# A change to a kernel

A Trainium2 kernel in Tile. Each change is traced through the code before it is run; then its result is given, and at the end why.

## The kernel

This version passes the check below. Parts that the changes do not touch are left out, as marked.

~~~python
from contextlib import ExitStack
from itertools import chain
import concourse.bass as bass
import concourse.tile as tile
from concourse import mybir
from concourse.bass import ds, ts
from concourse.masks import make_identity
from concourse._compat import with_exitstack
FP = mybir.dt.float32
BF = mybir.dt.bfloat16
F16 = mybir.dt.float16
I32 = mybir.dt.int32
U8 = mybir.dt.uint8
AF = mybir.ActivationFunctionType
ALU = mybir.AluOpType
AX = mybir.AxisListType
ET = mybir.EngineType
PSUM = bass.MemoryType.PSUM
DRAM = bass.MemoryType.DRAM
P = 128
D = 128
DE = 64
H = 8
EPS = 1e-5
SLOPE = 0.2
SUPER = 8
WIN = 42
QUAD = 4
UNIT = (2, 3, 4)
RING = 70
RROWS = 16
UNIT_TILES = 14
LANES = 8
QBLOCKS = 10
TABS = 3
OUT = 128
STR = 5
DIG = 10
PIECE = 100
ROW = 2 * D + 1
MARK = 2048.0
MAGIC = float(3 << 22)
NGRP = 4
AHEAD_GRP = 6
NB = 4
FIRST = 1
BEHIND = 3
AHEAD = 115
LEAD = 4
SURE = 3.75
CHUNKS = ((95, 7), (73, 7), (68, 6), (57, 5), (46, 4), (37, 3), (27, 3))
BECAUSE = "worked out within these bounds on the chip"
def _ceil(a, b):
    return -(-a // b)
def interleave(*jobs):
    jobs = [[g, max(n, 1), 0] for g, n in jobs]
    while jobs:
        job = min(jobs, key=lambda j: (j[2] + 0.5) / j[1])
        try:
            next(job[0])
            job[2] += 1
        except StopIteration:
            jobs.remove(job)
def some_steps(job, n):
    for _ in range(n):
        next(job, None)
        yield
class Later:
    def __init__(self):
        self.now = 0
        self.todo = {}
    def after(self, steps, job):
        self.todo.setdefault(self.now + steps, []).append(job)
    def step(self):
        self.now += 1
        for job in self.todo.pop(self.now, []):
            job()
    def rest(self):
        while self.todo:
            self.step()
            yield
@with_exitstack
def kernel_body(ctx: ExitStack, tc: tile.TileContext, n_edges, x, src, dst, ea, w_nv, w_qt, w_kt,
                    w_et, a1, a2, rows, cols, b2, out):
    nc = tc.nc
    NP = x.shape[0]
    NTN = NP // P
    NT = src.shape[1]
    NG = NT // SUPER
    NBIN = DIG * DIG
    assert NTN <= NBIN <= OUT and 2 * 5 * DIG <= NBIN and NG <= 512 and NP >= WIN
    chunks = []
    g0 = 0
    whole = sum(n for n, _ in CHUNKS)
    for i, (n, _) in enumerate(CHUNKS):
        n = NG - g0 if i == len(CHUNKS) - 1 else max(1, round(NG * n / whole))
        chunks.append((g0, n))
        g0 += n
    NC = len(chunks)
    means = [(min((g0 + n) * SUPER * P, n_edges) - g0 * SUPER * P) / NTN for g0, n in chunks]
    tiles_of = []
    for c in reversed(range(NC)):
        mean = sum(means[c:])
        needed = mean + SURE * mean ** 0.5 - P * sum(tiles_of)
        tiles_of.insert(0, max(_ceil(int(needed) + 1, P), CHUNKS[c][1]))
    chunks = [(g0, n, t, NTN * t) for (g0, n), t in zip(chunks, tiles_of)]
    unit_of = [max(u for u in UNIT if u == UNIT[0] or u * t <= UNIT_TILES) for t in tiles_of]
    units_in = [_ceil(NTN, u) for u in unit_of]
    sizes = [max(t for _, _, _, t in chunks[c::TABS]) * P for c in range(TABS)]
    assert all(chunks[c][3] * P == sizes[c] for c in range(TABS)) and all(u in UNIT for u in unit_of)
    base_of = [sum(sizes[:c % TABS]) for c in range(NC)]
    most_cols = max(n for _, n, _, _ in chunks) * SUPER
    spare = sum(sizes)
    assert all((n * SUPER) % (8 * STR) in (0, *range(LANES, 8 * STR)) for _, n, _, _ in chunks)
    from_slot = []
    carried = 0
    for c in range(TABS):
        mean = means[c] + carried
        carried = max(0, mean - tiles_of[c] * P)
        from_slot.append(min(tiles_of[c] * P, 8 * int((mean - SURE * mean ** 0.5) / 8)))
        assert 0 <= tiles_of[c] * P - from_slot[c] <= 2 * P
    room = [from_slot[c] if c < TABS else tiles_of[c] * P for c in range(NC)]
    most_tiles = max(u * t for u, t in zip(unit_of, tiles_of))
    NU = max(units_in)
    def quads_of(ct, nb):
        apart = [(s * ct + a, s * ct + min(a + QUAD, ct)) for s in range(nb) for a in range(0, ct, QUAD)]
        whole = [(a, min(a + QUAD, nb * ct)) for a in range(0, nb * ct, QUAD)]
        return apart if len(apart) == len(whole) else whole
    units = []
    start = 0
    for c, (_, _, ct, _) in enumerate(chunks):
# ... lines 132 to 137 left out
        for u in range(units_in[c]):
            nb = min(un, NTN - u * un)
            units.append({"c": c, "u": u, "b": u * un, "nb": nb, "ct": ct, "n": nb * ct, "quads": quads_of(ct, nb),
                          "nq": nq, "lag": lag, "start": start})
            start += nq
    first_unit = [sum(units_in[:c]) for c in range(NC)]
    const = ctx.enter_context(tc.tile_pool(name="const", bufs=1))
    keep = ctx.enter_context(tc.tile_pool(name="keep", bufs=1))
    dram = ctx.enter_context(tc.tile_pool(name="dram", bufs=1, space=DRAM))
    hn_tab = dram.tile([NP, D], FP, name="hn_tab")
    q_tab = dram.tile([NP, 3 * D], BF, name="q_tab")
    kv_tab = dram.tile([NP, 6 * D], BF, name="kv_tab")
    off_d = dram.tile([NT, P], U8, name="off_d")
    pl_d = dram.tile([4 * most_tiles, P], U8, name="pl_d")
    qrow_d = dram.tile([P, NT], I32, name="qrow_d")
    flag_d = dram.tile([P, NT], FP, name="flag_d")
    tab = dram.tile([spare + 8 * STR * P, ROW], FP, name="tab")
    late = ctx.enter_context(tc.tile_pool(name="late", bufs=1))
# ... lines 156 to 159 left out
    def wait_for(ins, other, reason):
        tc.add_manual_dep(ins, other.name, mybir.DependencyInfo(mybir.DependencyClass.Sync, mybir.DependencyReason.DATA),
                          reason=reason)
    def clear_ends(c):
        size = chunks[c][2] * P
        k = size - from_slot[c]
        for b in range(NTN if k > 0 else 0):
            at = base_of[c] + (b + 1) * size
            i = nc.sync.dma_start(out=tab[at - k:at, :].rearrange("(p j) r -> p (j r)", j=2), in_=blank[0:k // 2, :])
            for other in chain(*sent[:c]):
                tc.declare_no_dep(i.ins, other, reason="edges of the chunks before take no slot that is zeroed")
            ends_of[c].append(i.ins)
            yield
    ident = const.tile([P, P], FP, name="ident")
    make_identity(nc, ident)
    ident_b = const.tile([P, P], BF, name="ident_b")
    nc.vector.tensor_copy(ident_b, ident)
    minus_b = const.tile([P, P], BF, name="minus_b")
    nc.vector.tensor_scalar(minus_b, ident, -1.0, None, op0=ALU.mult)
    ones = const.tile([P, P], FP, name="ones")
    nc.vector.memset(ones, 1.0)
    scratch = ExitStack()
    once = scratch.enter_context(tc.tile_pool(name="once", bufs=1))
    first = once.tile([P, P], FP, name="first")
    nc.gpsimd.memset(first, 1.0)
    nc.gpsimd.affine_select(out=first, in_=first, compare_op=ALU.is_gt, fill=0.0, base=0,
                            pattern=[[1, P]], channel_multiplier=-1)
    nc.vector.scalar_tensor_tensor(first, ident, MARK, first, op0=ALU.mult, op1=ALU.add)
    first_b = const.tile([P, P], F16, name="first_b")
    nc.vector.tensor_copy(first_b, first)
    rest_b = const.tile([P, P], F16, name="rest_b")
    nc.vector.tensor_sub(rest_b, ones, first)
    def iota(name, n, base, step, mult, kind=FP, p=P, pattern=None):
        i = once.tile([p, n], I32, name=name + "_i")
        nc.gpsimd.iota(i, pattern=pattern or [[step, n]], base=base, channel_multiplier=mult)
        f = const.tile([p, n], kind, name=name)
        nc.vector.tensor_copy(f, i)
        return f
    slot_of = [iota(f"slot_of{c}", ct, 0, 1, ct) for c, (_, _, ct, _) in enumerate(chunks)]
    filled = [late.tile([P, NTN], FP, name=f"filled{c}") for c in range(3)]
    carry = [late.tile([P, NTN], FP, name=f"carry{c}") for c in range(2)]
    hole = late.tile([P, 8], FP, name="hole")
    hole_i = late.tile([P, 8], I32, name="hole_i")
    zeros = late.tile([P, ROW], FP, name="zeros")
    nc.vector.memset(zeros, 0.0)
    shift_of = [late.tile([P, 1], FP, name=f"shift_of{c}") for c in range(2)]
    iota_f = iota("iota_f", P, 1, 1, 0)
    bins_f = iota("bins_f", NBIN, 0, 1, 0)
    bins_b = const.tile([P, NBIN, STR], BF, name="bins_b")
    nc.vector.tensor_copy(bins_b, bins_f.unsqueeze(2).to_broadcast([P, NBIN, STR]))
    edge_f = iota("edge_f", 8 * STR, 0, P, 1)
    part1 = iota("part1", 1, 1, 0, 1)
    row_f = iota("row_f", 1, 0, 0, 1, p=STR * DIG)
    tens_f = iota("tens_f", DIG, 0, STR, 0, p=STR * DIG)
    rows_in = const.tile([STR * DIG, DIG], FP, name="rows_in")
    nc.vector.tensor_scalar(tens_f, tens_f, row_f, None, op0=ALU.subtract)
    nc.vector.tensor_scalar(rows_in, tens_f, 0.0, None, op0=ALU.is_le)
    nc.vector.scalar_tensor_tensor(rows_in, tens_f, -float(STR), rows_in, op0=ALU.is_gt, op1=ALU.mult)
    same = const.tile([STR * DIG, STR], FP, name="same")
    first_row = once.tile([STR * DIG, 1], FP, name="first_row")
# ... lines 220 to 222 left out
    third = const.tile([P, 1], FP, name="third")
# ... lines 224 to 228 left out
    a2_sb = const.tile([P, 32], FP, name="a2_sb")
    nc.vector.memset(a2_sb, 0.0)
    nc.scalar.dma_start(out=a2_sb[:, :H], in_=a2)
    b2_col = const.tile([P, 1], FP, name="b2_col")
# ... lines 233 to 236 left out
    w_ea = const.tile([P, 2, D], FP, name="w_ea")
    pools = [ctx.enter_context(tc.tile_pool(name="count", bufs=2)), ctx.enter_context(tc.tile_pool(name="plan", bufs=1)),
             ctx.enter_context(tc.tile_pool(name="ps_c", bufs=1, space=PSUM))]
    beside = []
    def pools_of(c):
        return beside if c == 1 else pools
    ps_t = ctx.enter_context(tc.tile_pool(name="ps_t", bufs=1, space=PSUM))
    t_bank = ps_t.tile([P, 512], FP, name="t_bank")
    with tc.tile_pool(name="bias_row", bufs=1) as bp:
        b2_row = bp.tile([1, 4, 32], FP, name="b2_row")
# ... lines 247 to 254 left out
    beta3 = const.tile([3, D], BF, name="beta3")
# ... lines 256 to 258 left out
    place1 = keep.tile([P, NT], U8, name="place1")
    block = keep.tile([P, NT], U8, name="block")
    base_i = keep.tile([1, NG], I32, name="base_i")
    trips = keep.tile([1, NC + 1], I32, name="trips")
    left = keep.tile([P, 1], FP, name="left")
    nc.vector.memset(left, 0.0)
    t_end = n_edges // P
    live = keep.tile([P, NT - t_end + 1], FP, name="live")
    slots = {}
    bounds = {}
    def index(c):
        g0, n, _, _ = chunks[c]
        t0, m = g0 * SUPER, n * SUPER
        raw_src, raw_dst = (xp.tile([P, most_cols], I32, name=name)[:, :m] for name in ("raw_src", "raw_dst"))
# ... lines 273 to 275 left out
        whole, f, offset = (xp.tile([P, most_cols + STR], FP, name=name)[:, :m] for name in ("whole", "f", "offset"))
# ... lines 277 to 284 left out
        head = xp.tile([1, NG], FP, name="head")
# ... lines 286 to 293 left out
        nc.vector.scalar_tensor_tensor(raw_src, f, float(P), whole, op0=ALU.mult, op1=ALU.add)
        inside = xp.tile([P, most_cols + STR], FP, name="whole")[:, :m]
# ... lines 296 to 298 left out
        nc.vector.scalar_tensor_tensor(inside, offset, float(WIN), inside, op0=ALU.is_lt, op1=ALU.mult)
# ... lines 300 to 309 left out
        for k, at in enumerate(range(0, m, QUAD * P)):
# ... lines 311 to 315 left out
            off_t = xp.tile([P, QUAD, P], U8, name=f"off_t{k % 2}")
# ... lines 317 to 325 left out
    def index_steps(c):
        return 12 + 2 * _ceil(chunks[c][1] * SUPER, QUAD * P)
    def whole_run():
        if t_end < NT:
            e_i = xp.tile([P, NT - t_end], I32, name="e_i")
            nc.gpsimd.iota(e_i, pattern=[[P, NT - t_end]], base=t_end * P, channel_multiplier=1)
            nc.vector.tensor_scalar(live[:, :NT - t_end], e_i, float(n_edges), None, op0=ALU.is_lt)
        bound_i = xp.tile([1, NG], I32, name="bound_i")
        nc.gpsimd.iota(bound_i, pattern=[[AHEAD, NG]], base=FIRST * NB * P - BEHIND * AHEAD - WIN, channel_multiplier=0)
        bounds["all"] = xp.tile([1, NG], FP, name="bound")
        nc.vector.tensor_scalar(bounds["all"], bound_i, float(NP - WIN), None, op0=ALU.min)
# ... lines 337 to 339 left out
    def count(c):
        g0, n, _, _ = chunks[c]
        cp, ip, ps_c = pools_of(c)
        hist = ps_c.tile([P, 512], FP, name="run")
# ... lines 344 to 348 left out
        for p0 in range(first_tile, last_tile, piece):
            w = min(piece, last_tile - p0)
            deep = ip.tile([P, piece], FP, name="f" if c == 0 else "deep")
            nc.vector.tensor_scalar(deep[:, :w], block[:, p0:p0 + w], 0.5, 1.0 / DIG, op0=ALU.add, op1=ALU.mult)
            nc.vector.tensor_scalar(deep[:, :w], deep[:, :w], -0.5, None, op0=ALU.add)
            nc.vector.tensor_scalar(deep[:, :w], deep[:, :w], MAGIC, None, op0=ALU.add)
            hi = cp.tile([P, piece], BF, name="hi")
# ... lines 356 to 358 left out
            lo = ip.tile([P, piece], BF, name="lo")
            if w % STR:
                nc.vector.memset(lo[:, w:], -1.0)
            nc.vector.scalar_tensor_tensor(lo[:, :w], hi[:, :w], -float(DIG), block[:, p0:p0 + w],
                                           op0=ALU.mult, op1=ALU.add)
            for t0 in range(0, w, wide):
                groups = _ceil(min(wide, w - t0), STR)
                if c == 0:
                    both = [xp.tile([P, wide * DIG], F16, name=f"one{i}_{t0 // wide % 2}") for i in range(2)]
                else:
                    one = cp.tile([P, NBIN, STR], F16, name="one").rearrange("p a b -> p (a b)")
                    both = [one[:, i * wide * DIG:(i + 1) * wide * DIG] for i in range(2)]
                two = []
                for v, o in zip((hi, lo), both):
                    o = o.rearrange("p (g b k) -> p g b k", b=DIG, k=STR)
                    nc.vector.tensor_tensor(
                        o[:, :groups], v[:, t0:t0 + groups * STR].rearrange("p (g k) -> p g k", k=STR).unsqueeze(2)
                        .to_broadcast([P, groups, DIG, STR]),
                        bins_b[:, :DIG, :].unsqueeze(1).to_broadcast([P, groups, DIG, STR]), op=ALU.is_equal)
                    two.append(o)
                yield
                for g in range(groups):
# ... lines 381 to 384 left out
        below[c] = so = pools_of(c)[1].tile([STR * DIG, STR + 1, DIG], FP, name="below")
        nc.vector.memset(so[:, 0, :], 0.0)
        nc.vector.tensor_mul(so[:, 1:, :], hist[:STR * DIG, :STR * DIG].rearrange("p (k b) -> p k b", k=STR),
                             same.unsqueeze(2).to_broadcast([STR * DIG, STR, DIG]))
        for k in range(2, STR + 1):
            nc.vector.tensor_add(so[:, k, :], so[:, k, :], so[:, k - 1, :])
        yield
    def over_rows(a):
        return rows_in[:, a:a + 1].to_broadcast([STR * DIG, P])
    def plan(c):
        ct = chunks[c][2]
        _, ip, ps_c = pools_of(c)
        bank = ps_c.tile([P, 512], FP, name="run")
# ... lines 398 to 401 left out
        least = ip.tile([P, 2], FP, name="least")
        here = filled[c % 3]
        if c == 0:
            nc.vector.tensor_reduce(least[:, 1:2], bank[:, 0:NTN], AX.X, ALU.max)
        else:
            nc.vector.tensor_add(here, bank[:, 0:NTN], carry[(c - 1) % 2])
            nc.vector.tensor_reduce(least[:, 1:2], here, AX.X, ALU.max)
        nc.vector.tensor_scalar(least[:, 1:2], least[:, 1:2], MARK, 1e6, op0=ALU.is_ge, op1=ALU.mult)
        nc.vector.tensor_scalar(here, bank[:, 0:NTN] if c == 0 else here, least[:, 1:2], None, op0=ALU.subtract)
        nc.vector.tensor_scalar(shift_of[c % 2], least[:, 1:2], base_of[c] - MARK, None, op0=ALU.add)
        if c < NC - 1:
            nc.vector.tensor_scalar(carry[c % 2], here, -float(ct * P), 0.0, op0=ALU.add, op1=ALU.max)
            nc.vector.tensor_scalar(carry[c % 2], carry[c % 2], float(room[c + 1]), None, op0=ALU.min)
        if c < TABS:
            nc.vector.tensor_reduce(least[:, 0:1], here, AX.X, ALU.min)
            nc.vector.tensor_scalar(trips[:, c:c + 1], least[0:1, 0:1], float(from_slot[c]), None, op0=ALU.is_lt)
        yield
    def clear_holes(c):
        ct = chunks[c][2]
        some = values(trips[0:1, c:c + 1], ET.Pool, 1)[0]
        for arm in tc.Switch({ET.Pool: some}, 2):
            for b in range(NTN if arm == 1 else 0):
                nc.gpsimd.tensor_scalar(hole[:, 0:ct], slot_of[c], filled[c % 3][:, b:b + 1], float(base_of[c] + b * ct * P - spare),
                                        op0=ALU.is_ge, op1=ALU.mult)
                nc.gpsimd.tensor_tensor(hole[:, 0:ct], hole[:, 0:ct], slot_of[c], op=ALU.add)
                nc.gpsimd.tensor_scalar(hole_i[:, 0:ct], hole[:, 0:ct], float(spare), None, op0=ALU.add)
                for j in range(ct):
                    i = nc.gpsimd.indirect_dma_start(
                        out=tab[:, :], out_offset=bass.IndirectOffsetOnAxis(ap=hole_i[:, j:j + 1], axis=0),
                        in_=zeros, in_offset=None)
                    for other in chain(sent[c - 1] if c else (), sent[c], sent[c + 1]):
                        tc.declare_no_dep(i.ins, other, reason="what is zeroed is no edge's slot")
                    holes_of[c].append(i.ins)
    def values(row, engine, high):
        return nc.values_load_multi_w_load_instructions(
            row, engines=[engine], min_val=0, max_val=high, skip_runtime_bounds_check_because=BECAUSE)[1]
    def place_slots(c):
        g0, n, ct, tiles = chunks[c]
# ... lines 440 to 442 left out
        slots[c] = [late.tile([P, batch], I32, name=f"slots{c % 2}_{k}") for k in range(_ceil(nt, batch))]
        flags = {}
        first_none = max(0, t_end - g0 * SUPER)
        run = ps_c.tile([P, 512], FP, name="run")
# ... lines 447 to 450 left out
        if c > 0:
            nc.vector.tensor_add(strips[:, :NTN, :], strips[:, :NTN, :],
                                 carry[(c - 1) % 2].unsqueeze(2).to_broadcast([P, NTN, STR]))
        ones_of = {}
        def select(t0):
            m = min(STR, nt - t0)
            one = cp.tile([P, NBIN, STR], F16, name="one")
            nc.vector.tensor_tensor(
                one[:, :, :m], bins_b[:, :, :m],
                block[:, g0 * SUPER + t0:g0 * SUPER + t0 + m].unsqueeze(1).to_broadcast([P, NBIN, m]), op=ALU.is_equal)
            ones_of[t0] = one[:, :, :m]
        def add(t0, matrix):
            o = ones_of[t0]
            nc.tensor.matmul(strips[:, :, :o.shape[2]], lhsT=matrix, rhs=o, start=False, stop=False, skip_group_check=True)
        to_put = []
        def put_flags():
            for t0, t1, rank in to_put:
                nc.sync.dma_start(out=flag_d[:, g0 * SUPER + t0:g0 * SUPER + t1], in_=rank[:, :t1 - t0])
            to_put.clear()
        def settle(t0, t1):
# ... lines 471 to 475 left out
            rank = cp.tile([P, 8 * STR], FP, name="rank")
            most = base_of[c] + ct * P
            nc.vector.tensor_scalar(rank[:, :m], num, float(most + (room[c + 1] if c < NC - 1 else 0)), None, op0=ALU.is_ge)
            nc.vector.scalar_tensor_tensor(rank[:, :m], blk, float(OUT), rank[:, :m], op0=ALU.is_ge, op1=ALU.max)
            to = cp.tile([P, 8 * STR], FP, name="to")
            if c < NC - 1:
                nxt = chunks[c + 1][2] * P
                far = cp.tile([P, 8 * STR], FP, name="far")
                nc.vector.tensor_scalar(far[:, :m], num, float(most), None, op0=ALU.is_ge)
                nc.vector.tensor_scalar(to[:, :m], blk, float(nxt - ct * P), float(base_of[c + 1] - most), op0=ALU.mult, op1=ALU.add)
                nc.vector.tensor_mul(far[:, :m], far[:, :m], to[:, :m])
# ... lines 487 to 496 left out
            some = cp.tile([P, 1], FP, name="some")
# ... lines 498 to 501 left out
        for t0 in range(0, nt, STR):
# ... lines 503 to 508 left out
            if t0 == done:
                flags[t0] = cp.tile([P, batch], FP, name="num")
# ... lines 511 to 518 left out
    def ready(c):
        yield from count(c)
        yield from plan(c)
        yield from place_slots(c)
    def ready_steps(c):
        nt = chunks[c][1] * SUPER
        return _ceil(nt, (8 if c == 0 else 5) * STR) + 4 + 2 * _ceil(nt, STR)
    def ready_planned():
        return _ceil(chunks[0][1] * SUPER, 8 * STR) + 3
    def ready_enough():
        return ready_steps(0) - 2 * _ceil(chunks[0][1] * SUPER, STR) + 2 * 8 + 1
    def nodes():
        xts, hns, partss, parts2s, tpos, hTs, means, sqs, rs, mp = {}, {}, {}, {}, {}, {}, {}, {}, {}, {}
        size = {b: min(NB, NTN - b * NB) for b in range(_ceil(NTN, NB))}
        def load(b):
            n = size[b]
            xts[b] = np_.tile([P, NB, D], FP, name="xt")
            nc.sync.dma_start(out=xts[b][:, :n, :], in_=x_c[:, b * NB:b * NB + n, :])
        def centre(b):
            n, y = size[b], xts[b][:, :size[b], :]
            mean = np_.tile([P, NB], FP, name="mean_n")
            nc.vector.tensor_reduce(mean[:, :n], y, AX.X, ALU.add)
            nc.vector.tensor_scalar(mean[:, :n], mean[:, :n], 1.0 / D, None, op0=ALU.mult)
            nc.vector.tensor_sub(y, y, mean[:, :n].unsqueeze(2).to_broadcast([P, n, D]))
        def square(b):
            n = size[b]
            sqs[b] = np_.tile([P, NB, D], FP, name="sq_n")
            nc.scalar.activation(sqs[b][:, :n, :], xts[b][:, :n, :], AF.Square)
        def spread(b):
            n = size[b]
            var = np_.tile([P, NB], FP, name="var_n")
            nc.vector.tensor_reduce(var[:, :n], sqs.pop(b)[:, :n, :], AX.X, ALU.add)
            rs[b] = np_.tile([P, NB], FP, name="rstd_n")
            nc.vector.tensor_scalar(rs[b][:, :n], var[:, :n], 1.0 / D, EPS, op0=ALU.mult, op1=ALU.add)
        def root(b):
            nc.scalar.activation(rs[b][:, :size[b]], rs[b][:, :size[b]], AF.Sqrt)
        def scale(b):
            n, y = size[b], xts[b][:, :size[b], :]
            r = rs.pop(b)
            nc.vector.reciprocal(r[:, :n], r[:, :n])
            nc.vector.tensor_mul(y, y, r[:, :n].unsqueeze(2).to_broadcast([P, n, D]))
        def turn(b):
            tpos[b] = tps.tile([P, NB, P], FP, name="tp")
            xt = xts.pop(b)
            for j in range(size[b]):
                nc.tensor.transpose(tpos[b][:, j, :], xt[:, j, :], ident)
        def relu(b):
            n = size[b]
            hTs[b] = np_.tile([P, NB, P], FP, name="hT")
            nc.scalar.activation(hTs[b][:, :n, :], tpos.pop(b)[:, :n, :], AF.Relu)
            hns[b] = np_.tile([P, NB, D], FP, name="hn")
            partss[b] = np_.tile([P, NB, 3, D], BF, name="parts")
            parts2s[b] = np_.tile([P, NB, 3, 2 * D], BF, name="parts2")
        def project(b, j):
            mp[b, j] = mps.tile([P, 4, D], FP, name="mp")
            nc.tensor.matmul(mp[b, j].rearrange("p a d -> p (a d)"), lhsT=hTs[b][:, j, :],
                             rhs=w_all.rearrange("p a d -> p (a d)"), start=True, stop=False, skip_group_check=True)
        def biases(b, j):
            m = mp[b, j]
            nc.vector.tensor_add(m[:, 1:4:2, :], m[:, 1:4:2, :], bias_all[:, 1:4:2, :])
            nc.vector.tensor_add(hns[b][:, j, :], m[:, 0, :], bias_all[:, 0, :])
        def part(b, j, s):
            nc.scalar.activation(parts2s[b][:, j, s, :], mp[b, j][:, 2:4, :], AF.Copy)
            if s < 2:
                nc.vector.tensor_copy(partss[b][:, j, s, :], mp[b, j][:, 1, :])
            else:
                nc.scalar.activation(partss[b][:, j, s, :], mp[b, j][:, 1, :], AF.Copy)
        def take(b, j, s):
            nc.tensor.matmul(mp[b, j][:, 2:4, :], lhsT=minus_b, rhs=parts2s[b][:, j, s, :], start=False, stop=False,
                             skip_group_check=True)
            nc.tensor.matmul(mp[b, j][:, 1, :], lhsT=minus_b, rhs=partss[b][:, j, s, :], start=False, stop=s == 1,
                             skip_group_check=True)
        def store(b):
            t0, n = b * NB, size[b]
            i = nc.scalar.dma_start(out=kv_c[:, t0:t0 + n, :], in_=parts2s.pop(b)[:, :n].rearrange("p t s d -> p t (s d)"))
            for other in win_loads:
                tc.declare_no_dep(i.ins, other, reason="windows before lie in nodes that were done by then")
            nc.scalar.dma_start(out=hn_c[:, t0:t0 + n, :], in_=hns.pop(b)[:, :n, :])
            nc.scalar.dma_start(out=q_c[:, t0:t0 + n, :], in_=partss.pop(b)[:, :n].rearrange("p t s d -> p t (s d)"))
            stored[0] += n
        when = {}
        def at(t, order, job, *args):
            when.setdefault(t, []).append((order, len(when.get(t, ())), job, args))
# ... lines 602 to 623 left out
    acc = ctx.enter_context(tc.tile_pool(name="acc", bufs=1)).tile([P, NTN, D], FP, name="acc")
    most = late.tile([P, 1], FP, name="most")
    sums = late.tile([P, 1], FP, name="sums")
    less_of = [late.tile([P, NU], FP, name=f"less_of{c}") for c in range(2)]
    nothing = late.tile([P, 1], FP, name="nothing")
    nc.vector.memset(nothing, 1e30)
    sums_of = [late.tile([P, NU], FP, name=f"sums_of{c}") for c in range(2)]
    def sum_chunk(c, most_in):
# ... lines 632 to 635 left out
        if c > 0:
            fade = late.tile([P, 1], FP, name="fade_sums")
# ... lines 638 to 641 left out
        part = late.tile([P, 1], FP, name="part_sums")
# ... lines 643 to 645 left out
    def newest(top_of, old, new, pool):
        top = pool.tile([P, 1], FP, name="top")
        nc.vector.tensor_reduce(top, top_of, AX.X, ALU.max)
        nc.tensor.transpose(t_bank[0:1, 0:P], top, ident)
        top1 = pool.tile([1, 1], FP, name="top1")
        nc.vector.tensor_reduce(top1, t_bank[0:1, 0:P], AX.X, ALU.max)
        nc.tensor.matmul(t_bank[:, 0:1], lhsT=ones[0:1, :], rhs=top1, start=True, stop=True)
        shift = pool.tile([P, 2], FP, name="shift")
# ... lines 654 to 656 left out
        fade = pool.tile([P, 1], FP, name="fade")
        nc.scalar.activation(fade, shift[:, 1:2], AF.Exp, bias=shift[:, 0:1], scale=1.0)
        return fade, shift[:, 0:1]
    rring = ctx.enter_context(tc.tile_pool(name="pr", bufs=1)).tile([P, RROWS, ROW], FP, name="row")
    main = ctx.enter_context(ExitStack())
    p2 = main.enter_context(tc.tile_pool(name="p2", bufs=3))
    p1 = main.enter_context(tc.tile_pool(name="p1", bufs=2))
    ps_row = main.enter_context(tc.tile_pool(name="ps_row", bufs=2, space=PSUM))
    xp = setup.enter_context(tc.tile_pool(name="index", bufs=1))
# ... lines 666 to 668 left out
    np_ = setup.enter_context(tc.tile_pool(name="nodes", bufs=2))
# ... lines 670 to 672 left out
    weights = setup.enter_context(tc.tile_pool(name="weights", bufs=1))
    blank = weights.tile([P, 2 * ROW], FP, name="blank")
    nc.vector.memset(blank, 0.0)
    w_all = weights.tile([P, 4, D], FP, name="w_all")
    bias_all = weights.tile([P, 4, D], FP, name="bias_all")
    with tc.tile_pool(name="prep", bufs=1) as prep, tc.tile_pool(name="prep_ps", bufs=1, space=PSUM) as pps:
        row_bc = prep.tile([P, 3, D], FP, name="row_bc")
# ... lines 680 to 683 left out
        a1_sb = prep.tile([P, 3, D], FP, name="a1_sb")
        nc.sync.dma_start(out=a1_sb, in_=a1.rearrange("(s p) d -> p s d", p=P))
        wt = prep.tile([P, 3, D], FP, name="wt")
        for i, w in enumerate((w_qt, w_kt, w_et)):
            nc.sync.dma_start(out=wt[:, i, :], in_=w)
        col = prep.tile([P, 3], FP, name="col")
        nc.sync.dma_start(out=col, in_=cols)
        fold = pps.tile([P, 4, D], FP, name="fold")
# ... lines 692 to 696 left out
        colb = prep.tile([P, 3, P], FP, name="colb")
        for i in range(3):
            nc.vector.tensor_copy(colb[:, i, :], col[:, i:i + 1].to_broadcast([P, P]))
        bias_ps = pps.tile([P, D], FP, name="bias_ps")
# ... lines 701 to 706 left out
        mean = prep.tile([P, 4], FP, name="mean_w")
# ... lines 708 to 712 left out
        beta = prep.tile([1, D], FP, name="beta")
        beta_parts = prep.tile([1, 3, D], BF, name="beta_parts")
# ... lines 715 to 720 left out
    tps = setup.enter_context(tc.tile_pool(name="t_ps", bufs=1, space=PSUM))
    mps = setup.enter_context(tc.tile_pool(name="m_ps", bufs=2, space=PSUM))
    beside += [setup.enter_context(tc.tile_pool(name="count1", bufs=2)), setup.enter_context(tc.tile_pool(name="plan1", bufs=1)),
               setup.enter_context(tc.tile_pool(name="ps_c1", bufs=1, space=PSUM))]
    def nodes_for(g):
        while stored[0] * P < min(NP, FIRST * NB * P + AHEAD * (g - BEHIND)):
            next(node_steps)
    def first_nodes():
        while stored[0] < FIRST * NB and next(node_steps, 0) is None:
            yield
# ... lines 731 to 761 left out
    def first_stage():
# ... lines 763 to 767 left out
        def load(g):
# ... lines 769 to 771 left out
            ea_g = p2.tile([P, halves * P], FP, name="ea_t")
# ... lines 773 to 775 left out
            kv = p2.tile([3 * WIN, 2 * D], BF, name="kv")
# ... lines 777 to 779 left out
            offs = p2.tile([3 * WIN, SUPER * P], U8, name="offs")
# ... lines 781 to 783 left out
        def select(g):
            ea_g, kv, offs = got[g]
            sel = p1.tile([3 * WIN, SUPER * P], BF, name="sel")
            for k in range(2):
                part = ts(k, halves * P)
                nc.vector.tensor_scalar(sel[:, part], offs[:, part], third[:3 * WIN, :], None, op0=ALU.is_equal)
            got[g] = ea_g, kv, sel
        def evict(g, k, bank):
            at = (g * halves + k) * 2 % RROWS
            row = rring[:, at:at + 2, :]
            if k % 2 == 0:
                nc.scalar.activation(rring[:, at:at + 4, 0:1].rearrange("p (k b) r -> p k (b r)", b=2),
                                     place1[:, g * SUPER:(g + 1) * SUPER].rearrange("p (b k) -> p k b", b=2)[:, k:k + 2, :],
                                     AF.Copy)
            nc.scalar.activation(row[:, :, 1:ROW], bank, AF.Copy)
            for b in range(2):
                scatter(chunk_of[g], g, b * halves + k, row[:, b, :])
# ... lines 801 to 803 left out
        for g in range(NG):
            for k in range(halves):
                later.step()
                ea_g, kv, sel = got[g]
                bank = ps_row.tile([P, 2, 2 * D], FP, name="row_ps")
# ... lines 809 to 823 left out
    def second_stage():
        rows_of, qws, plss, state = {}, {}, {}, {}
        held = pb.tile([P, RING, ROW], FP, name="rows_of")
        held_q = pb.tile([P, QBLOCKS, 3 * D], BF, name="qw")
        state["s_ps"] = ps_s.tile([P, 512], FP, name="s_ps")
# ... lines 829 to 843 left out
        def load_q(i):
            b, nb = units[i]["b"], units[i]["nb"]
            qws[i] = held_q[:, q_place[i]:q_place[i] + nb, :]
            nc.sync.dma_start(out=qws[i], in_=q_tab.rearrange("(p t) d -> p t d", p=P)[:, b:b + nb, :])
        def places(i):
            n = units[i]["n"]
            nc.tensor.transpose(t_bank[:n, 0:P], rows_of[i][:, 0:n, 0:1].rearrange("p j r -> p (j r)"), ident)
        def put_places(i):
            n = units[i]["n"]
            plT = p3.tile([most_tiles, P], U8, name=f"plT{i % 2}")
            nc.scalar.activation(plT[:n, :], t_bank[:n, 0:P], AF.Copy)
            at = i % 4 * most_tiles
            queue = nc.sync if units[i]["c"] == NC - 1 else nc.scalar
            queue.dma_start(out=pl_d[at:at + n, :], in_=plT[:n, :])
        def spread_places(i):
            n = units[i]["n"]
            plss[i] = p1.tile([P, most_tiles * P], U8, name="pls")
            at = i % 4 * most_tiles
            nc.sync.dma_start(out=plss[i][:, 0:n * P], in_=pl_d[at:at + n, :].rearrange("t e -> (t e)").unsqueeze(0)
                              .to_broadcast([P, n * P]))
        def select(i):
            n = units[i]["n"] * P
            size = QUAD * P if units[i]["c"] < NC - 1 else n
            sel = p1.tile([P, most_tiles * P], BF, name="sel_q")
            for a in range(0, n, size):
                b = min(a + size, n)
                nc.vector.tensor_scalar(sel[:, a:b], plss[i][:, a:b], part1, None, op0=ALU.is_equal)
            plss[i] = sel
        def turn(i, q):
            a, b = units[i]["quads"][q]
            ct = units[i]["ct"]
            h_ps = ps_h.tile([P, QUAD * P], FP, name="h_ps")
# ... lines 876 to 879 left out
            for s in range(a // ct, (b - 1) // ct + 1):
                x0, x1 = max(a, s * ct), min(b, (s + 1) * ct)
                for k in range(3):
                    nc.tensor.matmul(h_ps[:, (x0 - a) * P:(x1 - a) * P], lhsT=qws[i][:, s, ts(k, D)],
                                     rhs=plss[i][:, x0 * P:x1 * P], start=False, stop=k == 2, skip_group_check=True)
        def steep(i, q):
            a, b = units[i]["quads"][q]
            m = b - a
            h_ps = state.pop((i, q))[:, 0:m * P]
            low = p3.tile([P, QUAD * P], FP, name="low")[:, 0:m * P]
            nc.scalar.activation(low, h_ps, AF.Copy, scale=SLOPE)
            nc.vector.tensor_max(rows_of[i][:, a:b, 1:D + 1],
                                 h_ps.rearrange("p (j e) -> p j e", j=m), low.rearrange("p (j e) -> p j e", j=m))
        def heads_of(i):
            n = units[i]["n"]
            for r in range(4):
                nc.tensor.matmul(state["s_ps"][32 * r:32 * (r + 1), 0:n * 32].rearrange("p (t e) -> p t e", t=n), lhsT=a2_sb,
                                 rhs=rows_of[i][:, 0:n, 1 + 32 * r:1 + 32 * (r + 1)], start=True, stop=True,
                                 skip_group_check=True)
        def add_bias(i):
            n = 32 * units[i]["n"]
            state["z"] = p3.tile([P, most_tiles * 32], FP, name="z")
            nc.scalar.activation(state["z"][:, 0:n], state["s_ps"][:, 0:n], AF.Identity, bias=b2_col)
        def by_slot(i):
            n = 32 * units[i]["n"]
            state["zt"] = p3.tile([P, most_tiles * 32], FP, name="zt")
            nc.vector.transpose(state["zt"][:, 0:n], state["z"][:, 0:n])
        def scores(i):
            w = units[i]
            c, b, nb, ct, n = w["c"], w["b"], w["nb"], w["ct"], w["n"]
            none = ps.tile([P, most_tiles], FP, name="none")[:, 0:n]
            nc.vector.tensor_tensor(none.rearrange("p (u j) -> p u j", u=nb), slot_of[c].unsqueeze(1).to_broadcast([P, nb, ct]),
                                    filled[c % 3][:, b:b + nb].unsqueeze(2).to_broadcast([P, nb, ct]), op=ALU.is_ge)
            summed = ps.tile([P, most_tiles], FP, name="summed")[:, 0:n]
# ... lines 914 to 916 left out
            state["score", i] = score = ps.tile([P, most_tiles], FP, name="score")
            state["top"] = ps.tile([P, 1], FP, name="top_of")
            nc.vector.tensor_tensor_reduce(score[:, 0:n], summed, none, 1.0, -3e38, op0=ALU.add, op1=ALU.max,
                                           accum_out=state["top"])
        def spread_top(i):
            nc.tensor.matmul(state["s_ps"][:, 0:P], lhsT=state["top"].to_broadcast([P, P]), rhs=ident, is_transpose=True,
                             start=True, stop=True, skip_group_check=True)
        def before(i):
            return less_of[units[i - 1]["c"] % 2][:, units[i - 1]["u"]:units[i - 1]["u"] + 1] if i > 0 else nothing
        def greatest(i):
            c, u = units[i]["c"], units[i]["u"]
            nc.vector.tensor_scalar(state["s_ps"][:, 0:P], state["s_ps"][:, 0:P], -1.0, before(i), op0=ALU.mult, op1=ALU.min,
                                    accum_out=less_of[c % 2][:, u:u + 1])
        def pieces(i):
            w = units[i]
            old = unit_of[w["c"] - 1]
            return w["b"] // old, (w["b"] + w["nb"] - 1) // old - w["b"] // old + 1
        def exponentials(i):
            c, u, n = units[i]["c"], units[i]["u"], units[i]["n"]
            score = state["score", i][:, 0:n]
            less = less_of[c % 2][:, u:u + 1]
            nc.scalar.activation(score, score, AF.Exp, bias=less, accum_out=sums_of[c % 2][:, u:u + 1])
            if c > 0:
                u0, k = pieces(i)
                state["fade", i] = ps.tile([P, UNIT[-1]], FP, name="fade_of")
                nc.scalar.activation(state["fade", i][:, 0:k], less_of[1 - c % 2][:, u0:u0 + k], AF.Exp, bias=less, scale=-1.0)
        def add_weights(c):
            sum_chunk(c, p3.tile([P, NU], FP, name="most_in"))
        def weights(i, q):
            state["w", i, q] = ws = []
            a, b = units[i]["quads"][q]
            for t in range(a, b):
                w = pw.tile([P, P], FP, name="w")
                ws.append(w)
                if units[i]["c"] == NC - 1 and t == b - 1:
                    state["peak", i, q] = w, t
                    continue
                nc.vector.tensor_scalar(w, iota_f, rows_of[i][:, t, 0:1], state["score", i][:, t:t + 1],
                                        op0=ALU.is_equal, op1=ALU.mult)
        def peaks(i, q):
            w, t = state.pop(("peak", i, q))
            nc.scalar.activation(w, iota_f, AF.Abs, bias=rows_of[i][:, t, 0:1], scale=-1.0)
            nc.scalar.activation(w, w, AF.Relu, bias=state["score", i][:, t:t + 1], scale=-4.0)
        def products(i, q):
            ct = units[i]["ct"]
            if q == 0:
                state["o_ps"] = ps_o.tile([P, 512], FP, name="o_ps")
            for t, w in enumerate(state.pop(("w", i, q)), units[i]["quads"][q][0]):
                nc.tensor.matmul(state["o_ps"][:, ts(t // ct, D)], lhsT=w, rhs=rows_of[i][:, t, D + 1:ROW], start=t == 0,
                                 stop=t % ct == ct - 1, skip_group_check=True)
        def add_sums(i):
            w = units[i]
            c, b, nb = w["c"], w["b"], w["nb"]
            state.pop(("score", i))
            if c == 0:
# ... lines 972 to 982 left out
        def at(when, turn_, job, *args):
            plan_of.setdefault(when, []).append((turn_, len(plan_of[when]) if when in plan_of else 0, job, args))
# ... lines 985 to 1019 left out
    def ring(size, length, done):
        place, owner, free = [], [None] * size, []
        for i, w in enumerate(units):
            at = place[-1] + length(units[i - 1]) if i else 0
            if at + length(w) > size:
                at = 0
            place.append(at)
            free.append(max((done(units[j]) for j in owner[at:at + length(w)] if j is not None), default=None))
            owner[at:at + length(w)] = [i] * length(w)
        return place, free
# ... lines 1030 to 1037 left out
    def load_at(i):
        return load_times[i]
    def all_sums():
        nu, un = units_in[NC - 1], unit_of[NC - 1]
        most_in = late.tile([P, NU], FP, name="most_in")
        most_of = late.tile([P, nu, un], FP, name="most_of")
        nc.vector.tensor_scalar(most, less_of[(NC - 1) % 2][:, nu - 1:nu], -1.0, None, op0=ALU.mult)
        sum_chunk(NC - 1, most_in)
        nc.vector.tensor_copy(most_of, most_in[:, 0:nu].unsqueeze(2).to_broadcast([P, nu, un]))
        return most_of.rearrange("p u b -> p (u b)")[:, 0:NTN]
    def count_left():
        nc.tensor.matmul(t_bank[:, 0:1], lhsT=ones, rhs=left, start=True, stop=True)
        nc.vector.tensor_scalar(trips[:, NC:NC + 1], t_bank[0:1, 0:1], 0.0, None, op0=ALU.is_gt)
    flag_of = []
    def any_left():
        flag_of.append(nc.values_load(trips[0:1, NC:NC + 1], min_val=0, max_val=1, skip_runtime_bounds_check_because=BECAUSE))
        yield
    def other_edges(most_of):
        with tc.tile_pool(name="others", bufs=1) as op, tc.tile_pool(name="others_ps", bufs=1, space=PSUM) as ops_:
            for arm in tc.Switch(flag_of[0], 2):
                if arm == 0:
                    continue
                with tc.For_i(0, NG, 1) as g:
                    b2_bc = op.tile([P, H], FP, name="b2_bc")
                    nc.sync.dma_start(out=b2_bc, in_=b2.to_broadcast([P, H]))
                    nc.vector.tensor_scalar(b2_bc, b2_bc, bend / H, None, op0=ALU.mult)
                    ea_t = op.tile([P, halves * P], FP, name="ea_t")
                    nc.sync.dma_start(out=ea_t, in_=ea.rearrange("g p f -> p g f")[:, ds(g, 1), :].rearrange("p a f -> p (a f)"))
                    to = op.tile([P, SUPER], I32, name="to_n")
                    nc.sync.dma_start(out=to, in_=dst[:, ds(g * SUPER, SUPER)])
                    qrow = op.tile([P, SUPER], I32, name="qrow_n")
                    nc.sync.dma_start(out=qrow, in_=qrow_d[:, ds(g * SUPER, SUPER)])
                    flag = op.tile([P, SUPER], FP, name="flag")
                    nc.sync.dma_start(out=flag, in_=flag_d[:, ds(g * SUPER, SUPER)])
                    qf = op.tile([P, SUPER], FP, name="qf")
                    nc.vector.tensor_copy(qf, qrow)
                    blk = op.tile([P, SUPER], FP, name="blk")
# ... lines 1075 to 1078 left out
                    pl = op.tile([P, SUPER], FP, name="pl")
                    nc.vector.scalar_tensor_tensor(pl, blk, -float(P), qf, op0=ALU.mult, op1=ALU.add)
                    row_f = op.tile([P, SUPER], FP, name="row_f")
# ... lines 1082 to 1084 left out
                    z = op.tile([P, SUPER, H], FP, name="z_n")
                    v = op.tile([P, SUPER, D], FP, name="v_n")
                    for k in range(SUPER):
                        kv = op.tile([P, 6 * D], BF, name="kv_n")
                        nc.gpsimd.indirect_dma_start(out=kv, out_offset=None, in_=kv_tab[:, :],
                                                     in_offset=bass.IndirectOffsetOnAxis(ap=to[:, k:k + 1], axis=0))
                        qr = op.tile([P, 3 * D], BF, name="qr")
                        nc.gpsimd.indirect_dma_start(out=qr, out_offset=None, in_=q_tab[:, :],
                                                     in_offset=bass.IndirectOffsetOnAxis(ap=qrow[:, k:k + 1], axis=0))
                        whole = op.tile([P, 2 * D], FP, name="whole_n")
# ... lines 1095 to 1101 left out
                        bank = ops_.tile([P, 512], FP, name="bank")
# ... lines 1103 to 1105 left out
                        low = op.tile([P, D], FP, name="low_n")
                        nc.vector.tensor_scalar(low, hid, SLOPE, None, op0=ALU.mult)
                        nc.vector.tensor_max(hid, hid, low)
                        bank = ops_.tile([P, 512], FP, name="bank")
                        nc.tensor.transpose(bank[:, 0:P], hid, ident)
                        hT = op.tile([P, P], FP, name="hT_n")
                        nc.vector.tensor_copy(hT, bank[:, 0:P])
                        bank = ops_.tile([P, 512], FP, name="bank")
# ... lines 1114 to 1116 left out
                    sc = op.tile([P, SUPER], FP, name="sc")
                    nc.vector.tensor_reduce(sc, z, AX.X, ALU.add)
                    nc.vector.tensor_scalar(sc, sc, 1.0 / bend, None, op0=ALU.mult)
                    none = op.tile([P, SUPER], FP, name="none_n")
# ... lines 1121 to 1124 left out
                    part = op.tile([P, 1], FP, name="part_n")
# ... lines 1126 to 1131 left out
                    with tc.For_i(0, NTN, 1) as b:
                        here = op.tile([P, SUPER], FP, name="here")
                        nc.vector.tensor_tensor(here, blk, bins_f[:, ds(b, 1)].to_broadcast([P, SUPER]), op=ALU.is_equal)
                        bank = ops_.tile([P, 512], FP, name="bank")
                        for k in range(SUPER):
                            w = op.tile([P, P], FP, name="w_n")
# ... lines 1138 to 1146 left out
    def fetch(k, pair):
        t0, n = groups[k]
        tiles.append(pair)
        xt, hn = pair
        nc.sync.dma_start(out=hn, in_=hn_v[:, t0:t0 + n, :])
        nc.sync.dma_start(out=xt, in_=x_v[:, t0:t0 + n, :])
    def fetch_early():
        for k in range(early):
            at = 2 * NGRP * D * k
            fetch(k, [spare_rows[:, at + i * NGRP * D:at + (i + 1) * NGRP * D].rearrange("p (t d) -> p t d", t=NGRP)
                      for i in range(2)])
            yield
# ... lines 1159 to 1162 left out
    for c in range(NC + 1):
# ... lines 1164 to 1186 left out
        if c == 0:
# ... lines 1188 to 1192 left out
            pb = main.enter_context(tc.tile_pool(name="pb", bufs=1))
            ps = main.enter_context(tc.tile_pool(name="ps", bufs=5))
            pq = main.enter_context(tc.tile_pool(name="pq", bufs=4))
            pw = main.enter_context(tc.tile_pool(name="pw", bufs=8))
            p3 = main.enter_context(tc.tile_pool(name="p3", bufs=1))
            ps_h = main.enter_context(tc.tile_pool(name="ps_h", bufs=2, space=PSUM))
            ps_s = main.enter_context(tc.tile_pool(name="ps_s", bufs=1, space=PSUM))
            ps_o = main.enter_context(tc.tile_pool(name="ps_o", bufs=1, space=PSUM))
# ... lines 1201 to 1207 left out
    with tc.tile_pool(name="last", bufs=1, reuse_waits="tile") as lp:
        gamma = lp.tile([P, D], FP, name="gamma")
        ones3 = lp.tile([3, P], BF, name="ones3")
        nc.vector.memset(ones3, 1.0)
        def fetch_late(k):
            fetch(k, [lp.tile([P, NGRP, D], FP, name=f"{v}{k}")[:, :groups[k][1], :] for v in ("xt", "hn")])
# ... lines 1214 to 1222 left out
        rinv = lp.tile([P, 1], FP, name="rinv")
        nc.vector.reciprocal(rinv, t_bank[:, 0:1])
        nc.vector.tensor_scalar(part_of, part_of, rinv, None, op0=ALU.mult)
        var = lp.tile([P, NTN], FP, name="var")
        with tc.tile_pool(name="out_ps", bufs=5, space=PSUM) as ops_:
            for k, ((t0, n), (xt, hn)) in enumerate(zip(groups, tiles)):
# ... lines 1229 to 1232 left out
                bank = ops_.tile([P, NGRP, D], FP, name="out_ps")[:, :n, :]
# ... lines 1234 to 1251 left out
def kernel(x, src, dst, edge_attr_64, **weights):
# ... lines 1253 to 1260 left out
    def columns(v):
        return np.ascontiguousarray(np.pad(v, (0, edges - e)).reshape(edges // P, P).T)
# ... lines 1263 to 1279 left out
    ins = [nc.dram_tensor(f"in_{k}", a.shape, mybir.dt.from_np(a.dtype), kind="ExternalInput").ap()
           for k, a in arrays.items()]
    out = nc.dram_tensor("out", (nodes, D), FP, kind="ExternalOutput").ap()
# ... lines 1283 to 1287 left out
~~~

## The check

Each version is built for the chip and then run in the instruction-level simulator with its race detector on. The run must end, and the outputs must be finite and agree with the reference within bounds. A version can fail by a data race, a semaphore race, a deadlock, NaN or inf, wrong values, a read of memory that it has not written, or a refusal by the build. The simulator fills memory that was never written with NaN and refuses most reads of bytes that still belong to an earlier tile. Tile gives a tile its slot at its first write; tiles of one tag take their slots in the order in which the code first writes them, while other ready work may be reordered; a deadlock over slots is found when the kernel is built. The race detector takes semaphore waits and drains, with what follows from them, as order. Queue order serves between TensorE's matmuls and transposes, except in the row-tile case below; on another engine it does not order a compute instruction's write after an earlier compute instruction's read, whatever the distance. It also counts as data races, when nothing orders them, two engines on one PSUM bank and 32-partition quadrant, reads included; two matmuls from different row tiles of one tiling mode into one bank and quadrant; and two Pool instructions in which different Q7 cores both read or both write the same 16 partitions, the cores being counted from each operand's start partition. A wait on an engine's compute instruction covers its earlier compute instructions. Most reads of SBUF or PSUM bytes last written under another tensor's name are refused, padding included.

## Change 1, to the kernel above

~~~diff
--- before.py
+++ after.py
@@ -27,11 +27,11 @@
 WIN = 42
 QUAD = 4
 UNIT = (2, 3, 4)
-RING = 70
+RING = 72
 RROWS = 16
-UNIT_TILES = 14
+UNIT_TILES = 12
 LANES = 8
-QBLOCKS = 10
+QBLOCKS = 12
 TABS = 3
 OUT = 128
 STR = 5
@@ -45,10 +45,10 @@
 NB = 4
 FIRST = 1
 BEHIND = 3
-AHEAD = 115
+AHEAD = 190
 LEAD = 4
 SURE = 3.75
-CHUNKS = ((95, 7), (73, 7), (68, 6), (57, 5), (46, 4), (37, 3), (27, 3))
+CHUNKS = ((57, 4), (43, 4), (43, 4), (43, 3), (33, 3), (33, 3), (33, 3), (33, 3), (33, 3), (33, 3), (19, 2))
 BECAUSE = "worked out within these bounds on the chip"
 def _ceil(a, b):
     return -(-a // b)
@@ -196,7 +196,7 @@
         nc.vector.tensor_copy(f, i)
         return f
     slot_of = [iota(f"slot_of{c}", ct, 0, 1, ct) for c, (_, _, ct, _) in enumerate(chunks)]
-    filled = [late.tile([P, NTN], FP, name=f"filled{c}") for c in range(3)]
+    filled = [late.tile([P, NTN], FP, name=f"filled{c}") for c in range(4)]
     carry = [late.tile([P, NTN], FP, name=f"carry{c}") for c in range(2)]
     hole = late.tile([P, 8], FP, name="hole")
     hole_i = late.tile([P, 8], I32, name="hole_i")
@@ -400,7 +400,7 @@
                              stop=a == DIG - 1, skip_group_check=True)
         yield
         least = ip.tile([P, 2], FP, name="least")
-        here = filled[c % 3]
+        here = filled[c % 4]
         if c == 0:
             nc.vector.tensor_reduce(least[:, 1:2], bank[:, 0:NTN], AX.X, ALU.max)
         else:
@@ -421,7 +421,7 @@
         some = values(trips[0:1, c:c + 1], ET.Pool, 1)[0]
         for arm in tc.Switch({ET.Pool: some}, 2):
             for b in range(NTN if arm == 1 else 0):
-                nc.gpsimd.tensor_scalar(hole[:, 0:ct], slot_of[c], filled[c % 3][:, b:b + 1], float(base_of[c] + b * ct * P - spare),
+                nc.gpsimd.tensor_scalar(hole[:, 0:ct], slot_of[c], filled[c % 4][:, b:b + 1], float(base_of[c] + b * ct * P - spare),
                                         op0=ALU.is_ge, op1=ALU.mult)
                 nc.gpsimd.tensor_tensor(hole[:, 0:ct], hole[:, 0:ct], slot_of[c], op=ALU.add)
                 nc.gpsimd.tensor_scalar(hole_i[:, 0:ct], hole[:, 0:ct], float(spare), None, op0=ALU.add)
@@ -909,7 +909,7 @@
             c, b, nb, ct, n = w["c"], w["b"], w["nb"], w["ct"], w["n"]
             none = ps.tile([P, most_tiles], FP, name="none")[:, 0:n]
             nc.vector.tensor_tensor(none.rearrange("p (u j) -> p u j", u=nb), slot_of[c].unsqueeze(1).to_broadcast([P, nb, ct]),
-                                    filled[c % 3][:, b:b + nb].unsqueeze(2).to_broadcast([P, nb, ct]), op=ALU.is_ge)
+                                    filled[c % 4][:, b:b + nb].unsqueeze(2).to_broadcast([P, nb, ct]), op=ALU.is_ge)
             summed = ps.tile([P, most_tiles], FP, name="summed")[:, 0:n]
             zt = state["zt"][:, 0:32 * n].rearrange("p (t h) -> p t h", h=32)
             nc.vector.tensor_reduce(summed, zt[:, :, 0:H], AX.X, ALU.add, apply_absolute_value=True)
~~~

### Trace

1. The diff, hunk by hunk.
 - `RING` 70 to 72, `UNIT_TILES` 14 to 12, `QBLOCKS` 10 to 12: these touch the shapes of `held` and `held_q`, the unit sizes, `most_tiles` and `NU`.
 - `AHEAD` 115 to 190: `nodes_for` and the iota behind `bounds["all"]`.
 - `CHUNKS`: seven entries become eleven. This alters tables, `tiles_of`, `base_of`, `from_slot`, `room`, and the number of `slot_of` tiles.
 - `filled`: three tiles become four, with the index `c % 4` in `plan`, `clear_holes` and `scores`.

2. Chunk sums. The old first members are 95+73+68+57+46+37+27 = 403. The new ones are 57+43+43+43+33·6+19 = 403. The tile counts are 35 before and 4·3+3·7+2 = 35 after. `NG` is not printed, but both lists scale by the same `whole`.

3. Does `tiles_of` rise above the listed values? `NTN` is unseen, so 98 is taken as a sample; it fits the old list too (403·1024/98 = 4211, plus 3.75·64.9 = 243, gives 4454 of 4480).
 - c=10: 198.5+52.8+1 = 252, so 2 tiles.
 - c=9: 543+87-256 = 375, so 3.
 - c=6: 1578+149-1408 = 319, so 3.
 - c=3: 2717+195-2560 = 352, so 3.
 - c=1: 3615+225-3456 = 385, so 4.
 - c=0: 4454-3968 = 486, so 4.
 
 The list is returned unchanged.

4. The asserts.
 - `chunks[c][3] * P == sizes[c]` takes maxima over c::3. The tiles are 4,3,3,3 then 4,3,3,2 then 4,3,3, so the first member is the greatest in each.
 - `unit_of`: t=4 gives 3 (3·4 = 12), t=3 gives 4 (12), t=2 gives 4 (8). All lie in `UNIT`.
 - `(n * SUPER) % 40` is a multiple of 8, hence 0 or at least 8.
 - `from_slot` at the sample: c=0 mean 595.6 less 91.5 gives 504, gap 8. c=1 mean 449+83 gives about 440, gap 72. c=2 mean about 470 gives about 384, gap 128. All are at most 256, so `blank[0:k // 2, :]` needs at most 128 partitions.

5. Units by hand.
 - First: ct=4, nb=3. `quads_of` has three quads either way and takes `apart`: (0,4), (4,8), (8,12).
 - Middle: ct=3, nb=4. There are four apart against three whole, so quads cross blocks; `for s in range(a // ct, (b - 1) // ct + 1)` in `turn` splits each product at the block border. The old list already had this shape.
 - Last: ct=2, nb=4, n=8. Two quads, (0,4) and (4,8), each covering two blocks exactly.
 - `products` uses `ts(t // ct, D)`, at most 4·128 = 512 fp32 columns, one bank. `heads_of` uses 12·32 = 384 columns of `s_ps`.

6. `pieces` across a change of unit size. From unit 3 to unit 4 (c=3): b=0 gives blocks 0 to 3, old units 0 and 1, k=2. b=8 gives 8//3=2 and 11//3=3, k=2. `fade_of` has `UNIT[-1]` = 4 columns, so it fits. From 4 to 4, k=1. What `add_sums` does with them is left out.

7. Rings. `held` has 72 = 6·12 rows and the last chunk's units take 8. `ring` wraps with `at = 0` when a unit does not fit, and records `free` from the owners. `held_q` has 12 blocks: four units of three or three units of four, where ten held three of three or two of four. No unit exceeds its ring.

8. `filled`: is any index left at `% 3`? The printed users are `plan`, `clear_holes` and `scores`, all at `% 4`. `plan(c)` writes all of `here` before any reader: for c=0 from `bank`, otherwise by `tensor_add`. With four tiles, a plan three chunks ahead writes another tile than the scores still read, so the change widens the margin. `carry[c % 2]`: `ready` finishes `place_slots(c)`, the reader of `carry[(c-1) % 2]`, before its next run plans c+1, provided the hidden driver takes the chunks in turn.

9. Space. Growth: `held` 2·257·4 = 2056 bytes, `held_q` 2·384·2 = 1536, one `filled` about 392, four small `slot_of`. Shrinkage: `pls` and `sel_q` 2·(256+512) = 1536, `z` and `zt` 512, `NU` 49 to 33, and the `slots` tiles, which follow chunk columns (760+584 down to 456+344, about 2176 bytes). The `index` tiles shrink as `most_cols` goes from 760 to 456. On balance there is no growth.

10. `AHEAD`. `nodes_for(g)` asks for `min(NP, 512 + 190*(g - 3))`. For g=0 that is -58, so no step is forced; `first_nodes` supplies 512. The bound iota has base 512-570-42 = -100, step 190: -100, 90, 280 and so on; it was 125 at g=0. Does a window start at -100? The printed clip is only `float(NP - WIN), None, op0=ALU.min`, an upper one. A window start taken as the smaller of head and bound would be negative in group 0 unless something also holds it at zero. The lines forming `head` and `base_i`, and those after `bounds["all"]`, are left out, so neither a clip at 0 nor its absence can be shown. This stays open.

11. Does the bound still match what is stored for later groups? At g=10 it is 512+1330-42 = 1800, so the window ends at 1842, and `nodes_for(10)` demands 512+1330 = 1842. The two formulas move together, so the no-dependency of `store` on `win_loads` keeps its stated ground.

12. Table reuse. Chunk c+3 takes chunk c's region, as before; with smaller chunks it comes sooner. The scatter and loads touch `tab`, and the printed exemptions on it name only `sent`: `clear_ends` exempts chunks before c, whose regions are disjoint or below `from_slot`, and `clear_holes` the chunk itself and its neighbours. Tile orders the other accesses, as far as the left-out lines do not exempt them. The driver and `scatter` are left out.

13. Weighing. The counts, asserts, banks, rings and `filled` uses all close on printed lines. The riskiest point is the -100 bound of group 0, which would give an access out of bounds (G) if nothing hidden clips it; no printed line closes it or proves it. The riskiest access closed is the `filled` one, by the `% 4` in all three users. The forecast is a pass, with clear doubt from the negative bound.

Verdict before the run: it passes the check (chance of passing: 57 in 100).

### Result

The version read memory that it had not written, or went out of bounds.

~~~text
OOBError: RegAP byte_offset=4294813696 out of bounds for memref kv_tab_65 with byte size max_offset=19267584
~~~

## Trying a fix

Step 10 found it: the offset is 2^32 - 153600, and 153600 bytes are 100 rows of `kv_tab` at 1536 bytes, so group 0's window starts at row -100. A floor of zero on `bounds["all"]` is needed; it keeps `AHEAD` at 190 and moves only group 0's bound.

~~~diff
--- before.py
+++ after.py
@@ -334,5 +334,5 @@
         nc.gpsimd.iota(bound_i, pattern=[[AHEAD, NG]], base=FIRST * NB * P - BEHIND * AHEAD - WIN, channel_multiplier=0)
         bounds["all"] = xp.tile([1, NG], FP, name="bound")
-        nc.vector.tensor_scalar(bounds["all"], bound_i, float(NP - WIN), None, op0=ALU.min)
+        nc.vector.tensor_scalar(bounds["all"], bound_i, float(NP - WIN), 0.0, op0=ALU.min, op1=ALU.max)
     x_c, hn_c, kv_c, q_c = (v.rearrange("(t p) d -> p t d", p=P) for v in (x, hn_tab, kv_tab, q_tab))
     win_loads = []
~~~

Only the entry -100 becomes 0; the next is 90 already. Group 0 then reads rows 0 to 41, inside the 512 nodes that `first_nodes` supplies, so the stated ground of the exemption in `store` holds. The patch adds no tile and no instruction. The run stopped early, so a fault in the reuse of the tables by eleven chunks, or in hidden scheduling lines, could still appear; a pass is likelier. Chance of passing: 77 in 100.

The patched version passed the check.

The pass confirms that a floor of zero in the bound cures the fault. It adds no ordering and keeps every part of the change; the patched version was not run on a chip. Rows 0 to 41 rest on left-out lines that take the smaller of head and bound. Lowering `BEHIND` to 2 would also make the first term positive, but `nodes_for` would then ask for nodes sooner.

## Why change 1 failed

The rule, that a DMA must stay inside its tensor, comes from the message. Before the change `AHEAD = 115` protected these lines: the first term was 512 − 345 − 42 = 125, so the upper clip alone was enough. That the window start goes through the printed helper `values`, with `min_val=0` and its runtime check skipped, is inferred, since the lines that load it are left out.

On a chip (not run) the window would lie outside the table. The Trainium skill, on debugging hangs, ties a DMA to an invalid address to an abort; whether this address is invalid there, or merely other data, is not settled.

The trace in hindsight. Step 10 computed the negative first term and named the one-sided `op0=ALU.min`, then left the point open because a clip at zero might stand in hidden lines. Step 13 turned an open address fault into a pass.

What was not weighed is also printed: `values` states `min_val=0` while skipping the check, as code does that expects its inputs to be nonnegative. Without a floor the limit follows from the base: 3·`AHEAD` may be at most 512 − 42 = 470, so `AHEAD` at most 156. 115 keeps it and 190 does not; the patched version passes at 190 because it has the floor.

Step 11 tested g=10 only, where the term is 1800; the agreement of the two formulas says nothing of the sign at g=0. The sample `NTN` of 98 is confirmed by the size in the message, 12544 rows of 1536 bytes.

To carry over. When a constant that is subtracted in the base of an index sequence is raised, evaluate the first term, and treat a negative value with only an upper clip in the printed chain as the likely failure, especially where a printed register load declares `min_val=0` and skips its runtime check.
